# Retimed lookahead for marking the adjacency pieces and for the row-maximum steps within each superblock

A Trainium2 kernel in raw Bass, reviewed for correctness before it was run.

## The reference

~~~python
import numpy as np
import jax
import jax.numpy as jnp
def _softmax(x, axis=-1):
    return jax.nn.softmax(x, axis=axis)
def _gelu(x):
    return jax.nn.gelu(x, approximate=True)
def _silu(x):
    return jax.nn.silu(x)
def _sigmoid(x):
    return jax.nn.sigmoid(x)
def _layernorm(x, axis=-1, eps=1e-5):
    m = jnp.mean(x, axis=axis, keepdims=True)
    v = jnp.var(x, axis=axis, keepdims=True)
    return (x - m) / jnp.sqrt(v + eps)
def _scatter_add(tgt, idx, src, axis=0):
    return tgt.at[idx].add(src)
def _segment_sum(src, seg, n):
    return jax.ops.segment_sum(src, seg, n)
kernel_name = 'mk_adj_resnorm_d1_adj_64_a9d521'
def setup_inputs(seed: int = 0):
    np.random.seed(seed)
    _w = jnp.asarray
    def _rec_inputs():
        import jax
        import jax.numpy as jnp
        _gk = jax.random.key(seed)
        x = -9.806e-05 + 1 * jax.random.normal(jax.random.fold_in(_gk, 1), (8192, 64), jnp.float32)
        _a = jax.random.bernoulli(jax.random.fold_in(_gk, 2), 0.000976562, (8192, 8192))
        adj = _a.astype(jnp.int32)
        return x, adj
    x, adj = _rec_inputs()
    def _L0_gnn_setup():
        import jax, jax.numpy as jnp
        import numpy as np
        ALPHA = 0.2
        NEG_BIG = -9000000000000000.0
        key = jax.random.key(seed)
        k1, k2, k3, k4, k5 = jax.random.split(key, 5)
        N, M, F_in, F_out = (8192, 8192, 64, 64)
        item_embs = jax.random.normal(k1, (N, F_in), dtype=jnp.float32)
        entity_embs = jax.random.normal(k2, (M, F_in), dtype=jnp.float32)
        adj = jax.random.randint(k3, (N, M), 0, 2, dtype=jnp.int32)
        W = jax.random.normal(k4, (F_in, F_out), dtype=jnp.float32)
        a = jax.random.normal(k5, (2 * F_out, 1), dtype=jnp.float32)
        return {'item_embs': item_embs, 'entity_embs': entity_embs, 'adj': adj, 'W': W, 'a': a}
    _L0_gnn_all = _L0_gnn_setup()
    _L0_gnn_in = {k: v for k, v in _L0_gnn_all.items() if k in ('entity_embs', 'W', 'a', )}
    del _L0_gnn_all
    return {
        "x": x,
        "adj": adj,
        "L0_gnn_entity_embs": _L0_gnn_in["entity_embs"],
        "L0_gnn_W": _L0_gnn_in["W"],
        "L0_gnn_a": _L0_gnn_in["a"],
    }
def reference(x, adj, L0_gnn_entity_embs, L0_gnn_W, L0_gnn_a):
    import jax
    import jax.numpy as jnp
    def _L0_gnn_ref(item_embs, entity_embs, adj, W, a):
        import jax, jax.numpy as jnp
        import numpy as np
        ALPHA = 0.2
        NEG_BIG = -9000000000000000.0
        F_out = W.shape[1]
        Wh = item_embs @ W
        We = entity_embs @ W
        a1 = a[:F_out, 0]
        a2 = a[F_out:, 0]
        scores = (Wh @ a1)[:, None] + (We @ a2)[None, :]
        e = jnp.where(scores > 0, scores, ALPHA * scores)
        e = jnp.where(adj > 0, e, NEG_BIG)
        attention = jax.nn.softmax(e, axis=1)
        entity_emb_weighted = attention @ entity_embs
        h_prime = entity_emb_weighted + item_embs
        return jax.nn.elu(h_prime)
    x = _layernorm(x + _L0_gnn_ref(x, L0_gnn_entity_embs, adj, L0_gnn_W, L0_gnn_a), axis=-1)
    return x
_drawn_inputs = setup_inputs
def setup_inputs(seed=0):
    import zlib
    import numpy as np
    out = dict(_drawn_inputs(seed))
    spreads = {}
    factors = {}
    for name, (base, spread) in spreads.items():
        noise = np.random.default_rng([zlib.crc32(name.encode()), seed]).standard_normal(out[name].shape)
        drawn = base * np.exp(spread * noise) if base else spread * noise
        out[name] = jnp.asarray(drawn.astype(out[name].dtype))
    for name, factor in factors.items():
        out[name] = (out[name] * factor).astype(out[name].dtype)
    return out
~~~

## The kernel before

This version passed the check below.

~~~python
import concourse.bass as bass
from concourse import mybir
from contextlib import ExitStack
def gat_resnorm_kernel(
    nc: bass.Bass,
    x: bass.AP,
    adj: bass.AP,
    ent: bass.AP,
    w: bass.AP,
    a: bass.AP,
    out: bass.AP,
):
    fp32 = mybir.dt.float32
    bf16 = mybir.dt.bfloat16
    ALU = mybir.AluOpType
    ACT = mybir.ActivationFunctionType
    AX = mybir.AxisListType
    P = 128
    N, F = x.shape
    M = ent.shape[0]
    SB = 512
    NB = SB // P
    NS = N // SB
    NT = M // P
    NPAIR = NT // 2
    NC = 4
    QC = M // NC
    CT = QC // P
    LH = 2
    LB = NB // LH
    SLOTS = 6
    TURN = 3
    assert TURN * NC % SLOTS == 0 and NS % TURN == 1
    NQ = NC * NB
    G = 32
    LEAD = 4
    ALPHA = 0.2
    BIG = 2.0 ** 53
    EPS = 1e-5
    CREDIT = 4
    NX = 4
    GP = 3
    NGP = NPAIR // CREDIT * GP
    x_rows = x.rearrange("(n p) f -> p n f", p=P)
    out_rows = out.rearrange("(n p) f -> p n f", p=P)
    adj_rows = adj.rearrange("(n p) m -> p n m", p=P)
    ent_tiles = ent.rearrange("(t p) f -> p t f", p=P)
    ctx = ExitStack()
    with ctx:
        def sb(name, shape, dt):
            return ctx.enter_context(nc.sbuf_tensor(name, shape, dt))
        def pb(name, shape, dt):
            return ctx.enter_context(nc.psum_tensor(name, shape, dt))
        def sem(name):
            return ctx.enter_context(nc.semaphore(name))
        marks = [sb(f"marks{i}", [P, NB, QC], bf16) for i in range(SLOTS)]
        v_bcast = sb("v_bcast", [P, M], fp32)
        ent_sb = sb("ent_sb", [P, NT, F], fp32)
        expo = sb("expo", [P, NX, SB], fp32)
        probs = sb("probs", [P, CREDIT, 2, SB], fp32)
        dsum = sb("dsum", [P, 2, SB], fp32)
        w8_bcast = sb("w8_bcast", [P, TURN, SB], fp32)
        hsum = sb("hsum", [P, SB], fp32)
        w8_diag = hsum
        x_sb = sb("x_sb", [P, NB, F], fp32)
        y_a = sb("y_a", [P, NB, F], fp32)
        y_b = sb("y_b", [P, NB, F], fp32)
        d_rows = sb("d_rows", [P, TURN, SB], bf16)
        ident_f = sb("ident_f", [P, P], fp32)
        ident_b = sb("ident_b", [P, P], bf16)
        neg_ident = sb("neg_ident", [P, P], bf16)
        ones_b = sb("ones_b", [P, P], bf16)
        den_sb = sb("den_sb", [2 * G, SB], fp32)
        per_g = sb("per_g", [2 * G, 1], fp32)
        ones_f = sb("ones_f", [P, P], fp32)
        fold = sb("fold", [P, F], fp32)
        v_col = sb("v_col", [P, NT], fp32)
        nv8_col = sb("nv8_col", [P, NT], fp32)
        w_col = sb("w_col", [P, N // P], fp32)
        mean_ent = sb("mean_ent", [P, 1, F], fp32)
        w_cur = sb("w_cur", [P, NB], fp32)
        w8_cur = sb("w8_cur", [P, NB], fp32)
        vmax_part = sb("vmax_part", [P, TURN, NB, NC], fp32)
        junk = sb("junk", [P, QC], bf16)
        g_a = sb("g_a", [P, NB], fp32)
        g_b = sb("g_b", [P, NB], fp32)
        g_c = sb("g_c", [P, NB], fp32)
        d_parts = sb("d_parts", [P, NB, 3], bf16)
        e_a = sb("e_a", [P, NB, 1], fp32)
        e_b = sb("e_b", [P, NB, 1], fp32)
        e_flag = sb("e_flag", [P, NB, 1], fp32)
        e_rstd = sb("e_rstd", [P, NB, 1], fp32)
        zero = sb("zero", [P, 1, 1], fp32)
        minus_half = sb("minus_half", [P, NB, 1], fp32)
        x_all = probs[:, :, :, :].rearrange("p a b n -> p (a b n)").rearrange("p (n f) -> p n f", f=F)
        prod = marks[4][:, :, :].rearrange("p b m -> p (b m)").bitcast(fp32).rearrange("p (n f) -> p n f", f=F)
        early = marks[5][:, :, :].rearrange("p b m -> p (b m)").bitcast(fp32)
        w_in = early[0:F, 0:F]
        wT = early[0:F, 64:64 + F]
        a_in = early[0:F, 128:130]
        a_wide = early[0:F, 256:256 + 2 * P].rearrange("p (c n) -> p c n", c=2)
        wa = early[:, 512:512 + 2 * F].rearrange("p (c o f) -> p c o f", c=2, o=1)
        v_rows = early[0:NT, 768:768 + P]
        mean_w = early[:, 1024:1024 + P]
        exp_ps = [pb(f"exp_ps{i}", [P, SB], fp32) for i in range(LEAD)]
        h_ps = pb("h_ps", [P, SB], fp32)
        epi_ps = pb("epi_ps", [P, NB, P], fp32)
        den_ps = pb("den_ps", [P, SB], fp32)
        misc_ps = epi_ps[:, :, :].rearrange("p b f -> p (b f)")
        adj_loaded = [[sem(f"adj_loaded{i}{h}") for h in range(LH)] for i in range(SLOTS)]
        const_loaded = sem("const_loaded")
        x_all_loaded = sem("x_all_loaded")
        ent_loaded = sem("ent_loaded")
        v_bcast_ps_ready = sem("v_bcast_ps_ready")
        v_bcast_ready = sem("v_bcast_ready")
        x_prod = sem("x_prod")
        pool_const = sem("pool_const")
        pro_dve = sem("pro_dve")
        pro_pe = sem("pro_pe")
        marked = sem("marked")
        maxed = sem("maxed")
        guard_step = sem("guard_step")
        d_rows_ps_ready = sem("d_rows_ps_ready")
        d_rows_ready = sem("d_rows_ready")
        w8_diag_ready = sem("w8_diag_ready")
        w8_ps_ready = sem("w8_ps_ready")
        w8_ready = sem("w8_ready")
        masked = sem("masked")
        expo_ready = sem("expo_ready")
        exp_done = sem("exp_done")
        summed = sem("summed")
        pv_done = sem("pv_done")
        h_copied = sem("h_copied")
        epi_ready = sem("epi_ready")
        epi_step = sem("epi_step")
        elu_exp = sem("elu_exp")
        rstd_ready = sem("rstd_ready")
        x_loaded = sem("x_loaded")
        out_stored = sem("out_stored")
        PRO_WA, PRO_V, PRO_ROWS, PRO_DVE = 5, 7, 8, 12
        NGUARD = 11
        NEPI = 16
        def slot(ph, c):
            return (ph * NC + c) % SLOTS
        def loads_of_slot(k, ph, c):
            return k * (TURN * NC // SLOTS) + (ph * NC + c) // SLOTS + 1
        STEP = NT // NQ
        MARK_AHEAD, MAX_AHEAD = 3, 2
        MARK_T, MAX_T = 1, 3
        GUARD_AT = (NQ - MAX_AHEAD - 1) * STEP + MAX_T + 1
        def step(s, k, ph, n):
            if isinstance(s, int) and (s + 1) * NQ + n >= NS * NQ:
                return None
            k, ph = after(k, ph)
            if n >= NQ:
                k, ph = after(k, ph)
            return k, ph, n % NQ
        def pair_of_gpsimd(pair):
            return pair // CREDIT * GP + min(pair % CREDIT, GP)
        def after(k, ph):
            return (k + (ph + 1) // TURN, (ph + 1) % TURN)
        def superblocks(eng, period):
            period(0, 0, 0, first=True)
            with eng.Fori(0, (NS - 1 - TURN) // TURN) as k:
                for ph in range(1, TURN + 1):
                    period(k * TURN + ph, *after(k, ph - 1))
            for s in range(NS - TURN, NS):
                period(s, s // TURN, s % TURN, last=(s == NS - 1))
        block = ctx.enter_context(nc.Block())
        @block.sync
        def _(sp):
            sp.dma_start(w_in, w).then_inc(const_loaded, 16)
            for c in range(2):
                sp.dma_start(a_in[:, c:c + 1], a[c * F:(c + 1) * F, :]).then_inc(const_loaded, 16)
            sp.dma_start(ent_sb[:, :, :], ent_tiles).then_inc(ent_loaded, 16)
            sp.dma_start(x_all, x_rows).then_inc(x_all_loaded, 16)
            sp.dma_start(x_sb[:, :, :], x_rows[:, 0:NB, :]).then_inc(x_loaded, 16)
            def store(s):
                sp.wait_ge(epi_step, (s + 1) * NEPI)
                sp.dma_start(out_rows[:, bass.ds(s * NB, NB), :], y_b[:, :, :]).then_inc(out_stored, 16)
            with sp.Fori(0, NS - 1) as s:
                store(s)
                sp.dma_start(x_sb[:, :, :], x_rows[:, bass.ds((s + 1) * NB, NB), :]).then_inc(x_loaded, 16)
            store(NS - 1)
            sp.wait_ge(out_stored, 16 * NS)
        @block.gpsimd
        def _(pool):
            def load(s, ph, c):
                for h in range(LH):
                    pool.dma_start(marks[slot(ph, c)][:, h * LB:(h + 1) * LB, :],
                                   adj_rows[:, bass.ds(s * NB + h * LB, LB), c * QC:(c + 1) * QC])\
                        .then_inc(adj_loaded[slot(ph, c)][h], 16)
            pool.memset(ident_f[:, :], 0.0).then_inc(pool_const, 1)
            pool.wait_ge(pool_const, 1)
            pool.affine_select(out=ident_f[:, :], in_=ident_f[:, :], compare_op=ALU.not_equal, fill=1.0,
                               base=0, pattern=[[-1, P]], channel_multiplier=1).then_inc(pool_const, 1)
            pool.memset(ones_f[:, :], 1.0).then_inc(pool_const, 1)
            pool.memset(mean_w, 1.0 / M).then_inc(pool_const, 1)
            pool.memset(ones_b[:, :], 1.0).then_inc(pool_const, 1)
            pool.memset(minus_half[:, :, :], -0.5).then_inc(pool_const, 1)
            pool.memset(per_g[:, :], 1.0 / G).then_inc(pool_const, 1)
            pool.memset(zero[:, :, :], 0.0).then_inc(pool_const, 1)
            pool.memset(d_rows[:, :, :], 0.0).then_inc(pool_const, 1)
            pool.wait_ge(ent_loaded, 16)
            for c in range(NC):
                load(0, 0, c)
            pool.wait_ge(pro_dve, PRO_WA)
            pool.wait_ge(x_all_loaded, 16)
            pool.tensor_tensor(x_all, x_all, wa[:, 0, :, :].broadcast_to([P, N // P, F]), ALU.mult)\
                .then_inc(x_prod, 1)
            pool.wait_ge(pro_dve, PRO_V)
            load(1, 1, 0)
            pool.wait_ge(pro_dve, PRO_DVE)
            pool.wait_ge(pro_pe, 4)
            load(1, 1, 1)
            def period(s, k, ph, first=False, last=False):
                _, ph1 = after(k, ph)
                _, ph2 = after(k, ph1)
                for pair in range(NPAIR):
                    if pair % CREDIT < GP:
                        n = s * NGP + pair_of_gpsimd(pair)
                        pool.wait_ge(exp_done, (s * NPAIR + pair + 1) * 2 + NX)
                        if pair == 0:
                            if not first:
                                pool.wait_ge(epi_ready, s)
                            pool.tensor_tensor(dsum[:, :, :], probs[:, 0, :, :],
                                               zero[:, :, :].broadcast_to([P, 2, SB]), ALU.add)\
                                .then_inc(summed, 1)
                        else:
                            pool.wait_ge(summed, n + GP)
                            pool.tensor_tensor(dsum[:, :, :], dsum[:, :, :], probs[:, pair % CREDIT, :, :],
                                               ALU.add).then_inc(summed, 1)
                    if pair == 6 and not last:
                        pool.wait_ge(masked, s * NT + CT)
                        load(s + 1, ph1, 2)
                    if pair == 14 and not last:
                        pool.wait_ge(masked, s * NT + 2 * CT)
                        load(s + 1, ph1, 3)
                    if pair == 22 and not last and not (isinstance(s, int) and s == NS - 2):
                        pool.wait_ge(masked, s * NT + 3 * CT)
                        load(s + 2, ph2, 0)
                    if pair == 30 and not last and not (isinstance(s, int) and s == NS - 2):
                        pool.wait_ge(masked, s * NT + 4 * CT)
                        load(s + 2, ph2, 1)
                    if pair == 12 and not first:
                        pool.wait_ge(epi_step, (s - 1) * NEPI + NEPI - 1)
                        pool.tensor_tensor(e_rstd[:, :, :], e_a[:, :, :], minus_half[:, :, :],
                                           ALU.pow).then_inc(rstd_ready, 1)
            pool.sem_inc(summed, GP)
            superblocks(pool, period)
            pool.wait_ge(epi_step, (NS - 1) * NEPI + NEPI - 1)
            pool.tensor_tensor(e_rstd[:, :, :], e_a[:, :, :], minus_half[:, :, :],
                               ALU.pow).then_inc(rstd_ready, 1)
        @block.scalar
        def _(act):
            def mark(k, ph, q):
                c, b = divmod(q, NB)
                if b % LB == 0:
                    act.wait_ge(adj_loaded[slot(ph, c)][b // LB], loads_of_slot(k, ph, c) * 16)
                piece = marks[slot(ph, c)][:, b, :]
                nc.scalar.activation(piece, piece, ACT.Relu, scale=-BIG, bias=BIG).then_inc(marked, 1)
            def copy_d_rows(s, ph):
                act.wait_ge(d_rows_ps_ready, s + 1)
                nc.scalar.activation(d_rows[0:3, ph, :], misc_ps[0:3, :], ACT.Copy).then_inc(d_rows_ready, 1)
            def diag_w8(s):
                act.wait_ge(guard_step, s * NGUARD + 6)
                for b in range(NB):
                    ins = nc.scalar.activation(w8_diag[:, b * P:(b + 1) * P], ident_f[:, :], ACT.Copy,
                                               scale=w8_cur[:, b:b + 1])
                ins.then_inc(w8_diag_ready, 1)
            def copy_w8(s, ph):
                act.wait_ge(w8_ps_ready, s + 1)
                nc.scalar.activation(w8_bcast[:, ph, :], misc_ps[:, :], ACT.Copy).then_inc(w8_ready, 1)
            def copy_h(s):
                act.wait_ge(pv_done, (s + 1) * NPAIR + CREDIT)
                nc.scalar.activation(den_sb[:, :], den_ps[0:2 * G, :], ACT.Copy)
                nc.scalar.activation(hsum[:, :], h_ps[:, :], ACT.Copy).then_inc(h_copied, 1)
            def exp_of_h(s):
                act.wait_ge(epi_step, s * NEPI + 8)
                nc.scalar.activation(y_b[:, :, :], y_b[:, :, :], ACT.Exp).then_inc(elu_exp, 1)
            def period(s, k, ph, first=False, last=False):
                k1, ph1 = after(k, ph)
                for t in range(NT):
                    g = s * NT + t
                    act.wait_ge(expo_ready, g + 1)
                    if t % 2 == 0:
                        act.wait_ge(pv_done, s * NPAIR + t // 2 + 1)
                        if t // 2 % CREDIT < GP:
                            act.wait_ge(summed, s * NGP + pair_of_gpsimd(t // 2) + 1)
                    nc.scalar.activation(probs[:, t // 2 % CREDIT, t % 2, :], expo[:, t % NX, :], ACT.Exp,
                                         bias=v_col[:, t:t + 1]).then_inc(exp_done, 1)
                    if t == 2 and not first:
                        copy_h(s - 1)
                    if t == 18 and not first:
                        exp_of_h(s - 1)
                    if t % STEP == MARK_T and step(s, k, ph, MARK_AHEAD + t // STEP):
                        mark(*step(s, k, ph, MARK_AHEAD + t // STEP))
                    if not last:
                        if t == GUARD_AT + 1:
                            copy_d_rows(s + 1, ph1)
                            diag_w8(s + 1)
                        if t == GUARD_AT + 3:
                            copy_w8(s + 1, ph1)
            act.sem_inc(exp_done, NX)
            for c in range(NC):
                for q in range(c * NB, (c + 1) * NB):
                    mark(0, 0, q)
                for m in range(c * NB, (c + 1) * NB):
                    act.wait_ge(v_bcast_ps_ready, m + 1)
                    nc.scalar.activation(v_bcast[:, m * SB:(m + 1) * SB], exp_ps[m % LEAD][:, :], ACT.Copy)\
                        .then_inc(v_bcast_ready, 1)
            act.wait_ge(pool_const, 9)
            copy_d_rows(0, 0)
            diag_w8(0)
            copy_w8(0, 0)
            for q in range(MARK_AHEAD):
                mark(0, 1, q)
            superblocks(act, period)
            copy_h(NS - 1)
            exp_of_h(NS - 1)
        @block.vector
        def _(dve):
            def chained(ins, semaphore, count):
                ins.then_inc(semaphore, 1)
                dve.wait_ge(semaphore, count)
            dve.wait_ge(pool_const, 9)
            nc.vector.tensor_copy(ident_b[:, :], ident_f[:, :]).then_inc(pro_dve, 1)
            nc.vector.tensor_scalar(neg_ident[:, :], ident_f[:, :], -1.0, None, ALU.mult).then_inc(pro_dve, 1)
            dve.wait_ge(const_loaded, 48)
            for c in range(2):
                ins = nc.vector.tensor_scalar(a_wide[:, c, :], ones_f[0:F, :], a_in[:, c:c + 1], None, ALU.mult)
            ins.then_inc(pro_dve, 1)
            dve.wait_ge(pro_pe, 1)
            nc.vector.tensor_copy(wT, misc_ps[0:F, 0:F]).then_inc(pro_dve, 1)
            dve.wait_ge(pro_pe, 2)
            chained(nc.vector.tensor_copy(wa[:, :, 0, :],
                                          misc_ps[:, 128:128 + 2 * F].rearrange("p (c f) -> p c f", c=2)),
                    pro_dve, 5)
            dve.wait_ge(ent_loaded, 16)
            chained(nc.vector.tensor_tensor(prod, ent_sb[:, :, :], wa[:, 1, :, :].broadcast_to([P, NT, F]), ALU.mult),
                    pro_dve, 6)
            chained(nc.vector.tensor_reduce(v_col[:, :], prod, AX.X, ALU.add), pro_dve, 7)
            dve.wait_ge(pro_pe, 3)
            nc.vector.tensor_copy(v_rows, epi_ps[0:NT, 0, :]).then_inc(pro_dve, 1)
            nc.vector.tensor_scalar(nv8_col[:, :], v_col[:, :], -(1.0 - ALPHA), None, ALU.mult).then_inc(pro_dve, 1)
            nc.vector.tensor_tensor(fold[:, :], ident_f[:, 0:F], ident_f[:, F:2 * F], ALU.add).then_inc(pro_dve, 1)
            def w_and_mean():
                dve.wait_ge(x_prod, 1)
                nc.vector.tensor_reduce(w_col[:, :], x_all, AX.X, ALU.add).then_inc(pro_dve, 1)
                dve.wait_ge(pro_pe, 4)
                chained(nc.vector.tensor_copy(mean_ent[:, 0, :], epi_ps[:, 1, 0:F]), pro_dve, PRO_DVE)
            def row_max(ph, q):
                c, b = divmod(q, NB)
                nc.vector.tensor_tensor_reduce(out=junk[:, :], in0=v_bcast[:, c * QC:(c + 1) * QC],
                                               in1=marks[slot(ph, c)][:, b, :], scale=1.0,
                                               scalar=-3.0e38, op0=ALU.subtract, op1=ALU.max,
                                               accum_out=vmax_part[:, ph, b, c:c + 1]).then_inc(maxed, 1)
            def guard(s, ph):
                n = s * NGUARD
                dve.wait_ge(maxed, (s + 1) * NQ)
                nc.vector.tensor_reduce(g_a[:, :], vmax_part[:, ph, :, :], AX.X, ALU.max).then_inc(guard_step, 1)
                chained(nc.vector.tensor_copy(w_cur[:, :], w_col[:, bass.ds(s * NB, NB)]), guard_step, n + 2)
                chained(nc.vector.tensor_tensor(g_b[:, :], g_a[:, :], w_cur[:, :], ALU.add), guard_step, n + 3)
                chained(nc.vector.scalar_tensor_tensor(out=g_a[:, :], in0=g_b[:, :], scalar=ALPHA, in1=g_b[:, :],
                                                       op0=ALU.mult, op1=ALU.max), guard_step, n + 4)
                chained(nc.vector.scalar_tensor_tensor(out=g_b[:, :], in0=w_cur[:, :], scalar=ALPHA, in1=g_a[:, :],
                                                       op0=ALU.mult, op1=ALU.subtract), guard_step, n + 5)
                chained(nc.vector.tensor_scalar(w8_cur[:, :], w_cur[:, :], 1.0 - ALPHA, None, ALU.mult),
                        guard_step, n + 6)
                chained(nc.vector.tensor_copy(d_parts[:, :, 0], g_b[:, :]), guard_step, n + 7)
                chained(nc.vector.tensor_tensor(g_a[:, :], g_b[:, :], d_parts[:, :, 0], ALU.subtract),
                        guard_step, n + 8)
                chained(nc.vector.tensor_copy(d_parts[:, :, 1], g_a[:, :]), guard_step, n + 9)
                chained(nc.vector.tensor_tensor(g_c[:, :], g_a[:, :], d_parts[:, :, 1], ALU.subtract),
                        guard_step, n + 10)
                chained(nc.vector.tensor_copy(d_parts[:, :, 2], g_c[:, :]), guard_step, n + 11)
            def wide(col):
                return col.broadcast_to([P, NB, F])
            def end_a(s):
                n = s * NEPI
                h, den = epi_ps[:, :, 0:F], epi_ps[:, :, F:F + 1]
                dve.wait_ge(epi_ready, s + 1)
                chained(nc.vector.tensor_scalar(e_flag[:, :, :], den, 0.0, None, ALU.is_equal), epi_step, n + 1)
                chained(nc.vector.tensor_tensor(e_a[:, :, :], den, e_flag[:, :, :], ALU.add), epi_step, n + 2)
                chained(nc.vector.reciprocal(e_b[:, :, :], e_a[:, :, :]), epi_step, n + 3)
                nc.vector.tensor_tensor(y_a[:, :, :], h, wide(e_b[:, :, :]), ALU.mult).then_inc(epi_step, 1)
                if not (isinstance(s, int) and s == 0):
                    dve.wait_ge(out_stored, s * 16)
                chained(nc.vector.tensor_tensor(y_b[:, :, :], mean_ent[:, :, :].broadcast_to([P, NB, F]),
                                                wide(e_flag[:, :, :]), ALU.mult), epi_step, n + 5)
                chained(nc.vector.tensor_tensor(y_a[:, :, :], y_a[:, :, :], y_b[:, :, :], ALU.add), epi_step, n + 6)
                dve.wait_ge(x_loaded, (s + 1) * 16)
                chained(nc.vector.tensor_tensor(y_a[:, :, :], y_a[:, :, :], x_sb[:, :, :], ALU.add), epi_step, n + 7)
                chained(nc.vector.tensor_scalar(y_b[:, :, :], y_a[:, :, :], 0.0, None, ALU.min), epi_step, n + 8)
            def end_b(s):
                n = s * NEPI
                dve.wait_ge(elu_exp, s + 1)
                chained(nc.vector.scalar_tensor_tensor(out=y_a[:, :, :], in0=y_a[:, :, :], scalar=0.0,
                                                       in1=y_b[:, :, :], op0=ALU.max, op1=ALU.add), epi_step, n + 9)
                chained(nc.vector.scalar_tensor_tensor(out=y_a[:, :, :], in0=y_a[:, :, :], scalar=-1.0,
                                                       in1=x_sb[:, :, :], op0=ALU.add, op1=ALU.add), epi_step, n + 10)
                chained(nc.vector.tensor_reduce(e_a[:, :, 0], y_a[:, :, :], AX.X, ALU.add), epi_step, n + 11)
                chained(nc.vector.scalar_tensor_tensor(out=y_a[:, :, :], in0=wide(e_a[:, :, :]), scalar=-1.0 / F,
                                                       in1=y_a[:, :, :], op0=ALU.mult, op1=ALU.add), epi_step, n + 12)
                chained(nc.vector.tensor_tensor(y_b[:, :, :], y_a[:, :, :], y_a[:, :, :], ALU.mult), epi_step, n + 13)
                chained(nc.vector.tensor_reduce(e_b[:, :, 0], y_b[:, :, :], AX.X, ALU.add), epi_step, n + 14)
                chained(nc.vector.tensor_scalar(e_a[:, :, :], e_b[:, :, :], 1.0 / F, EPS, ALU.mult, ALU.add),
                        epi_step, n + 15)
            def end_c(s):
                n = s * NEPI
                dve.wait_ge(rstd_ready, s + 1)
                nc.vector.tensor_tensor(y_b[:, :, :], y_a[:, :, :], wide(e_rstd[:, :, :]), ALU.mult)\
                    .then_inc(epi_step, 1)
            def period(s, k, ph, first=False, last=False):
                k1, ph1 = after(k, ph)
                for t in range(NT):
                    g = s * NT + t
                    if t == 0:
                        dve.wait_ge(w8_ready, s + 1)
                    n = MAX_AHEAD + t // STEP
                    maximum = step(s, k, ph, n) if t % STEP == MAX_T else None
                    if maximum:
                        dve.wait_ge(marked, (s + 1) * NQ + n + 1)
                        dve.wait_ge(maxed, (s + 1) * NQ + n)
                    dve.wait_ge(masked, g + 1)
                    dve.wait_ge(exp_done, g + 1)
                    nc.vector.scalar_tensor_tensor(out=expo[:, t % NX, :], in0=w8_bcast[:, ph, :],
                                                   scalar=nv8_col[:, t:t + 1], in1=exp_ps[t % LEAD][:, :],
                                                   op0=ALU.max, op1=ALU.add).then_inc(expo_ready, 1)
                    if maximum:
                        row_max(*maximum[1:])
                    if not first:
                        if t == 12:
                            end_a(s - 1)
                        if t == 20:
                            end_b(s - 1)
                        if t == 28:
                            end_c(s - 1)
                    if not last and t == GUARD_AT:
                        guard(s + 1, ph1)
            for n in range(NQ + MAX_AHEAD):
                if n % NB == 0 and n < NQ:
                    dve.wait_ge(v_bcast_ready, n + NB)
                dve.wait_ge(marked, n + 1)
                if n:
                    dve.wait_ge(maxed, n)
                row_max(n // NQ, n % NQ)
                if n == NQ - NB:
                    w_and_mean()
                if n == NQ - 1:
                    guard(0, 0)
            superblocks(dve, period)
            end_a(NS - 1)
            end_b(NS - 1)
            end_c(NS - 1)
        @block.tensor
        def _(pe):
            pe.wait_ge(pool_const, 9)
            pe.wait_ge(const_loaded, 48)
            nc.tensor.matmul(misc_ps[0:F, 0:F], w_in, ident_f[0:F, 0:F], start=True, stop=True).then_inc(pro_pe, 1)
            pe.wait_ge(pro_dve, 4)
            for c in range(2):
                mm = nc.tensor.matmul(misc_ps[:, 128 + c * F:128 + (c + 1) * F], a_wide[:, c, :], wT,
                                      start=True, stop=True)
            mm.then_inc(pro_pe, 1)
            pe.wait_ge(pro_dve, 7)
            nc.tensor.matmul(epi_ps[0:NT, 0, :], v_col[:, :], ident_f[:, :], start=True, stop=True)\
                .then_inc(pro_pe, 1)
            pe.wait_ge(pro_dve, PRO_ROWS)
            for t in range(NT):
                m = t // NB
                if t % NB == 0 and m >= LEAD:
                    pe.wait_ge(v_bcast_ready, m - LEAD + 1)
                mm = nc.tensor.matmul(exp_ps[m % LEAD][:, t % NB * P:(t % NB + 1) * P],
                                      ident_f[0:NT, t:t + 1].broadcast_to([NT, P]), v_rows,
                                      start=True, stop=True)
                if t % NB == NB - 1:
                    mm.then_inc(v_bcast_ps_ready, 1)
            for t in range(NT):
                mm = nc.tensor.matmul(epi_ps[:, 1, 0:F], mean_w, ent_sb[:, t, :], start=(t == 0), stop=(t == NT - 1))
            mm.then_inc(pro_pe, 1)
            def mask(s, ph, t, wait=True):
                if wait:
                    pe.wait_ge(expo_ready, s * NT + t - LEAD + 1)
                if t == 0:
                    pe.wait_ge(d_rows_ready, s + 1)
                bank = exp_ps[t % LEAD]
                nc.tensor.matmul(bank[:, :], ones_b[:, :], d_rows[:, ph, :], start=True, stop=True,
                                 skip_group_check=True)
                for b in range(NB):
                    mm = nc.tensor.matmul(bank[:, b * P:(b + 1) * P], marks[slot(ph, t // CT)][:, b, t % CT * P:(t % CT + 1) * P],
                                          neg_ident[:, :], start=False, stop=True,
                                          skip_group_check=True)
                mm.then_inc(masked, 1)
            def weighted(s, pair):
                pe.wait_ge(exp_done, (s * NPAIR + pair + 1) * 2 + NX)
                for i in range(2):
                    mm = nc.tensor.matmul(h_ps[i * F:(i + 1) * F, :], ent_sb[:, 2 * pair + i, :],
                                          probs[:, pair % CREDIT, i, :], start=(pair == 0), stop=(pair == NPAIR - 1),
                                          skip_group_check=True)
                if pair % CREDIT >= GP:
                    for i in range(2):
                        mm = nc.tensor.matmul(den_ps[i * G:(i + 1) * G, :], ones_f[:, 0:G],
                                              probs[:, pair % CREDIT, i, :], start=(pair == GP),
                                              stop=(pair == NPAIR - 1), skip_group_check=True)
                mm.then_inc(pv_done, 1)
            def guard_rows(s):
                pe.wait_ge(guard_step, s * NGUARD + 11)
                if not (isinstance(s, int) and s == 0):
                    pe.wait_ge(w8_ready, s)
                for b in range(NB):
                    mm = nc.tensor.matmul(misc_ps[0:3, b * P:(b + 1) * P], d_parts[:, b, :], ident_b[:, :],
                                          start=True, stop=True)
                mm.then_inc(d_rows_ps_ready, 1)
            def guard_w8(s):
                pe.wait_ge(d_rows_ready, s + 1)
                pe.wait_ge(w8_diag_ready, s + 1)
                nc.tensor.matmul(misc_ps[:, :], ones_f[:, :], w8_diag[:, :], start=True, stop=True)\
                    .then_inc(w8_ps_ready, 1)
            def turn(s):
                pe.wait_ge(h_copied, s + 1)
                pe.wait_ge(summed, (s + 1) * NGP + GP)
                if not (isinstance(s, int) and s == 0):
                    pe.wait_ge(epi_step, s * NEPI)
                for b in range(NB):
                    nc.tensor.matmul(epi_ps[:, b, 0:F], hsum[:, b * P:(b + 1) * P], fold[:, :],
                                     start=True, stop=True)
                    for i in range(2):
                        nc.tensor.matmul(epi_ps[:, b, F:F + 1], dsum[:, i, b * P:(b + 1) * P],
                                              ones_f[:, 0:1], start=(i == 0), stop=False)
                    mm = nc.tensor.matmul(epi_ps[:, b, F:F + 1], den_sb[:, b * P:(b + 1) * P], per_g[:, :],
                                          start=False, stop=True)
                mm.then_inc(epi_ready, 1)
            def period(s, k, ph, first=False, last=False):
                k1, ph1 = after(k, ph)
                for t in range(NT):
                    if t + LEAD < NT:
                        mask(s, ph, t + LEAD)
                    elif not last:
                        mask(s + 1, ph1, t + LEAD - NT)
                    if t == 1 and not first:
                        weighted(s - 1, NPAIR - 1)
                    if t % 2 == 1 and t > 1:
                        if t == 3 and not first:
                            pe.wait_ge(h_copied, s)
                        weighted(s, t // 2 - 1)
                    if t == 5 and not first:
                        turn(s - 1)
                    if not last and t == GUARD_AT + 1:
                        guard_rows(s + 1)
                    if not last and t == GUARD_AT + 2:
                        guard_w8(s + 1)
            pe.sem_inc(pv_done, CREDIT)
            pe.wait_ge(pro_dve, PRO_DVE)
            guard_rows(0)
            guard_w8(0)
            pe.wait_ge(v_bcast_ready, NT // NB)
            for t in range(LEAD):
                mask(0, 0, t, wait=False)
            superblocks(pe, period)
            weighted(NS - 1, NPAIR - 1)
            turn(NS - 1)
_INS = ["x", "adj", "L0_gnn_entity_embs", "L0_gnn_W", "L0_gnn_a"]
def kernel(**inputs):
    import numpy as _np
    import concourse.bacc as _bacc
    from concourse import mybir as _mybir
    from concourse.bass_utils import run_bass_kernel_spmd as _run
    nc = _bacc.Bacc("TRN2", target_bir_lowering=False, num_devices=1)
    arrays, args = {}, []
    for name in _INS:
        a = _np.ascontiguousarray(inputs[name])
        arrays[f"in_{name}_dram"] = a
        args.append(nc.dram_tensor(f"in_{name}_dram", a.shape, _mybir.dt.from_np(a.dtype), kind="ExternalInput").ap())
    shape = tuple(inputs["x"].shape)
    out = nc.dram_tensor("out_0_dram", shape, _mybir.dt.float32, kind="ExternalOutput").ap()
    gat_resnorm_kernel(nc, *args, out)
    r = _run(nc, [arrays], core_ids=[0])
    return r.results[0]["out_0_dram"]
~~~

## The change

Marking on the Scalar engine and the row maxima on the Vector engine run ahead of the superblock that consumes them. This version shortens both distances by one piece, so the prologue marks two pieces and reduces one piece of superblock 1 instead of three and two. It also marks on the first tile of each four-tile step. `GUARD_AT` is derived from these constants, so the guard chain for the next superblock follows its last row maximum automatically.

~~~diff
--- before.py
+++ after.py
@@ -144,10 +144,10 @@
             return (ph * NC + c) % SLOTS
         def loads_of_slot(k, ph, c):
             return k * (TURN * NC // SLOTS) + (ph * NC + c) // SLOTS + 1
         STEP = NT // NQ
-        MARK_AHEAD, MAX_AHEAD = 3, 2
-        MARK_T, MAX_T = 1, 3
+        MARK_AHEAD, MAX_AHEAD = 2, 1
+        MARK_T, MAX_T = 0, 3
         GUARD_AT = (NQ - MAX_AHEAD - 1) * STEP + MAX_T + 1
         def step(s, k, ph, n):
             if isinstance(s, int) and (s + 1) * NQ + n >= NS * NQ:
                 return None
~~~

## The check

The check is the build for the chip, then a run in the instruction-level simulator with its race detector on. The run must end, and the outputs must be finite and agree with the reference within bounds. The ways it can end:

A. it passes
B. a data race: two accesses to the same memory (SBUF, PSUM or DRAM) that nothing orders, a PSUM bank conflict among them
C. a semaphore race: a wait that different increments can meet, or an increment or clear that is not ordered with a wait and can change what the wait sees
D. deadlock or hang: instructions wait on each other for ever, whether the build finds the cycle, the simulator stops, or the run times out
E. NaN or inf turns up in an output or on the way
F. wrong values: finite, but they differ from the reference by more than the check allows
G. a read of memory that was never written or still holds another tile's data, or an access out of bounds
H. the build refuses the kernel: no space, an operand or instruction that the hardware rules do not allow, or a check of the builder such as low-precision accumulation
I. the chip stops the program with an error

## The review, before the run

Constants: `NT`=64, `NQ`=16, `STEP`=4, `LEAD`=4, `NS`=16. The derived value `GUARD_AT = (NQ - MAX_AHEAD - 1) * STEP + MAX_T + 1` moves from 13·4+4 = 56 to 14·4+4 = 60. Everything hung on `GUARD_AT` shifts by four tiles, so that comes first.

**Guard chain against the mask lookahead (least trusted).**
- At trip t the PE stream first runs `mask(s, ph, t + LEAD)`. From t = 60 it runs `mask(s + 1, ph1, t + LEAD - NT)`.
- At t = 60 this is tile 0 of the next superblock, which executes `pe.wait_ge(d_rows_ready, s + 1)` with the next superblock's index. In period 0 that means `d_rows_ready >= 2`.
- The only increments come from `copy_d_rows`. The prologue's `copy_d_rows(0, 0)` gives 1.
- The second comes from `copy_d_rows(1, 1)`, on ACT at t = `GUARD_AT + 1` = 61. It first does `act.wait_ge(d_rows_ps_ready, s + 1)`, which is `>= 2`.
- The second increment of `d_rows_ps_ready` comes from `guard_rows(1)`. That sits in the PE stream at `t == GUARD_AT + 1`, which is also 61.
- PE is therefore blocked at trip 60 on a value that needs its own trip 61. Waits hold the engine's in-order stream, so nothing can step over this one.
- Before the change, `guard_rows` sat at 57 and `guard_w8` at 58, ahead of the mask at 60. The placement needs `GUARD_AT + 1 < NT - LEAD`, which is 61 < 60 now.

**Do the other engines reach this point cleanly in period 0?**
- PE at t = 60 first needs `expo_ready >= 61`. Masks through tile 63 were issued by t = 59, so DVE can produce this.
- DVE at t = 59 runs row maximum n = 1+14 = 15. `guard(1)` at t = 60 waits for `maxed >= 32`: 17 from the prologue plus 15 at t = 3…59. This is met.
- DVE then finishes t = 61 to 63 as far as `exp_done` allows, with the ACT credit `NX` = 4. In period 1 it would need `w8_ready >= 2`.
- ACT exponentiates tile 61 and stops in `copy_d_rows`. `exp_done` stops, so Pool stops too. `sync` waits on `epi_step`.
- No other engine increments `d_rows_ps_ready`, so the stop is permanent, in the first superblock.

**Could something fail earlier?**
- `marked`: the prologue gives 16+2 = 18. At t = 3 DVE needs 16+1+1 = 18 for n = 1. At t = 63 it needs 33, and the mark of n = 16 at t = 56 supplies it.
- `maxed`: the wait at t = 3 needs 17 and the prologue supplies 17. `junk` stays ordered between row maxima.
- Load waits inside `mark`: the prologue covers b = 0 and 1, which take the half-0 wait. The period opens at n = 2, b = 2, where `b % LB == 0` takes the half-1 wait. Safe.
- Loads against marks: chunk 2 of the next superblock loads at pair 6 (t = 12) and is marked from t = 24. Chunk 3 loads at pair 14 (t = 28) and is marked from t = 40. Chunk 0 of the one after loads at pair 22 (t = 44) and is marked at t = 56. All are later than before.
- Slot reuse: loads still wait on `masked`. The row maxima of the overwritten chunk precede the guard of its own superblock, which precedes its masks. Safe.
- `prod` and `early` aliases in `marks[4]` and `marks[5]`: the load waits on `PRO_V`, `PRO_DVE` and `pro_pe` are untouched.
- `misc_ps`, `epi_ps`, `d_rows` and `w8_bcast` rotate by `TURN` or keep their waits. No new sharing is reached before the stop.
- Shapes, dtypes, allocations and numerics are unchanged, so nothing new for the build to refuse.
- `GUARD_AT + 3` = 63 still falls inside the trip range, so no step is silently dropped.

Chances: A 2%, B 2%, C 1%, D 93%, E 0.5%, F 0.5%, G 0.5%, H 0.5%, I 0%.

Forecast: D.

## The result

The version deadlocked.

~~~text
DeadlockException: Deadlock detected!
simulate(): machine quiescent with 38 timeline(s) still parked — deadlock:
  core 0 I-11497: parked on SemWait { wait: SyncWait { sync_type: semaphore, id: 136, ant_name: Some("epi_step"), wait_mode: sem_ge_reg, wait_value: None, wait_reg: Some("SP_tmp_65") }, receive_overhead_ns: 0 }
  core 0 I-11623: parked on SemWait { wait: SyncWait { sync_type: semaphore, id: 128, ant_name: Some("w8_ready"), wait_mode: sem_ge_reg, wait_value: None, wait_reg: Some("DVE_tmp_4225") }, receive_overhead_ns: 11 }
  core 0 I-1739: parked on SemWait { wait: SyncWait { sync_type: semaphore, id: 124, ant_name: Some("d_rows_ps_ready"), wait_mode: sem_ge_imm, wait_value: Some(2), wait_reg: None }, receive_overhead_ns: 8 }
  core 0 I-1741: parked on DeviceAcquire { device: Engine { engine: Activation, component: WAIT_STAGE }, role: OTHER, parts: DeviceParts { mask: 65535, mode: 0 } }
  core 0 I-1742: parked on DeviceAcquire { device: Engine { engine: Activation, component: WAIT_STAGE }, role: OTHER, parts: DeviceParts { mask: 65535, mode: 0 } }
  core 0 I-1743: parked on DeviceAcquire { device: Engine { engine: Activation, component: WAIT_STAGE }, role: OTHER, parts: DeviceParts { mask: 65535, mode: 0 } }
  core 0 I-1744: parked on DeviceAcquire { device: Engine { engine: Activation, component: WAIT_STAGE }, role: OTHER, parts: DeviceParts { mask: 65535, mode: 0 } }
  core 0 I-1746: parked on DeviceAcquire { device: Engine { engine: Activation, component: WAIT_STAGE }, role: OTHER, parts: DeviceParts { mask: 65535, mode: 0 } }
  core 0 I-222: parked on SemWait { wait: SyncWait { sync_type: semaphore, id: 131, ant_name: Some("exp_done"), wait_mode: sem_ge_reg, wait_value: None, wait_reg: Some("Pool_tmp_219") }, receive_overhead_ns: 8 }
  core 0 I-7277: parked on DeviceAcquire { device: Engine { engine: PE, component: WAIT_STAGE }, role: OTHER, parts: DeviceParts { mask: 65535, mode: 0 } }
  core 0 I-7277: parked on SemWait { wait: SyncWait { sync_type: semaphore, id: 125, ant_name: Some("d_rows_ready"), wait_mode: sem_ge_imm, wait_value: Some(2), wait_reg: None }, receive_overhead_ns: 29 }
  core 0 I-7278: parked on DeviceAcquire { device: Engine { engine: PE, component: WAIT_STAGE }, role: OTHER, parts: DeviceParts { mask: 65535, mode: 0 } }
  core 0 I-7279: parked on DeviceAcquire { device: Engine { engine: PE, component: WAIT_STAGE }, role: OTHER, parts: DeviceParts { mask: 65535, mode: 0 } }
  core 0 I-7280: parked on DeviceAcquire { device: Engine { engine: PE, component: WAIT_STAGE }, role: OTHER, parts: DeviceParts { mask: 65535, mode: 0 } }
[cut]
~~~

## The repair

A later version passed the same check. Against the failing version:

~~~diff
--- before.py
+++ after.py
@@ -38,7 +38,13 @@
     BIG = 2.0 ** 53
     EPS = 1e-5
     CREDIT = 4
-    NX = 4
+    NX = 8
+    XP, XO = 8, 6
+    NXT = NT // XP
+    ND = NT - NXT
+    RELU_AHEAD, ADD_AHEAD = 4, 1
+    FREE = NX + 1
+    assert ND % NX == 0 and ND % LEAD == 0
     GP = 3
     NGP = NPAIR // CREDIT * GP
     x_rows = x.rearrange("(n p) f -> p n f", p=P)
@@ -57,6 +63,7 @@
         v_bcast = sb("v_bcast", [P, M], fp32)
         ent_sb = sb("ent_sb", [P, NT, F], fp32)
         expo = sb("expo", [P, NX, SB], fp32)
+        relu_x = sb("relu_x", [P, SB], fp32)
         probs = sb("probs", [P, CREDIT, 2, SB], fp32)
         dsum = sb("dsum", [P, 2, SB], fp32)
         w8_bcast = sb("w8_bcast", [P, TURN, SB], fp32)
@@ -76,6 +83,8 @@
         fold = sb("fold", [P, F], fp32)
         v_col = sb("v_col", [P, NT], fp32)
         nv8_col = sb("nv8_col", [P, NT], fp32)
+        v8_col = sb("v8_col", [P, NT], fp32)
+        v2_col = sb("v2_col", [P, NT], fp32)
         w_col = sb("w_col", [P, N // P], fp32)
         mean_ent = sb("mean_ent", [P, 1, F], fp32)
         w_cur = sb("w_cur", [P, NB], fp32)
@@ -103,6 +112,7 @@
         v_rows = early[0:NT, 768:768 + P]
         mean_w = early[:, 1024:1024 + P]
         exp_ps = [pb(f"exp_ps{i}", [P, SB], fp32) for i in range(LEAD)]
+        exp_x_ps = pb("exp_x_ps", [P, SB], fp32)
         h_ps = pb("h_ps", [P, SB], fp32)
         epi_ps = pb("epi_ps", [P, NB, P], fp32)
         den_ps = pb("den_ps", [P, SB], fp32)
@@ -127,6 +137,8 @@
         w8_ready = sem("w8_ready")
         masked = sem("masked")
         expo_ready = sem("expo_ready")
+        relu_ready = sem("relu_ready")
+        x_exp_ready = sem("x_exp_ready")
         exp_done = sem("exp_done")
         summed = sem("summed")
         pv_done = sem("pv_done")
@@ -145,8 +157,8 @@
         def loads_of_slot(k, ph, c):
             return k * (TURN * NC // SLOTS) + (ph * NC + c) // SLOTS + 1
         STEP = NT // NQ
-        MARK_AHEAD, MAX_AHEAD = 2, 1
-        MARK_T, MAX_T = 0, 3
+        MARK_AHEAD, MAX_AHEAD = 3, 1
+        MARK_T, MAX_T = 1, 0
         GUARD_AT = (NQ - MAX_AHEAD - 1) * STEP + MAX_T + 1
         def step(s, k, ph, n):
             if isinstance(s, int) and (s + 1) * NQ + n >= NS * NQ:
@@ -155,6 +167,16 @@
             if n >= NQ:
                 k, ph = after(k, ph)
             return k, ph, n % NQ
+        def without_dve(t):
+            return t % XP == XO
+        def dve_tile(t):
+            return t - (t + XP - 1 - XO) // XP
+        def back(t, n):
+            d = 0
+            while n:
+                d += 1
+                n -= not without_dve(t - d)
+            return d
         def pair_of_gpsimd(pair):
             return pair // CREDIT * GP + min(pair % CREDIT, GP)
         def after(k, ph):
@@ -219,7 +241,7 @@
                 for pair in range(NPAIR):
                     if pair % CREDIT < GP:
                         n = s * NGP + pair_of_gpsimd(pair)
-                        pool.wait_ge(exp_done, (s * NPAIR + pair + 1) * 2 + NX)
+                        pool.wait_ge(exp_done, (s * NPAIR + pair + 1) * 2 + FREE)
                         if pair == 0:
                             if not first:
                                 pool.wait_ge(epi_ready, s)
@@ -282,17 +304,26 @@
                 k1, ph1 = after(k, ph)
                 for t in range(NT):
                     g = s * NT + t
-                    act.wait_ge(expo_ready, g + 1)
+                    if without_dve(t):
+                        act.wait_ge(x_exp_ready, s * NXT + t // XP + 1)
+                        exponents, bias = exp_x_ps[:, :], v2_col
+                    else:
+                        act.wait_ge(expo_ready, s * ND + dve_tile(t) + 1)
+                        exponents, bias = expo[:, dve_tile(t) % NX, :], v_col
                     if t % 2 == 0:
                         act.wait_ge(pv_done, s * NPAIR + t // 2 + 1)
                         if t // 2 % CREDIT < GP:
                             act.wait_ge(summed, s * NGP + pair_of_gpsimd(t // 2) + 1)
-                    nc.scalar.activation(probs[:, t // 2 % CREDIT, t % 2, :], expo[:, t % NX, :], ACT.Exp,
-                                         bias=v_col[:, t:t + 1]).then_inc(exp_done, 1)
+                    nc.scalar.activation(probs[:, t // 2 % CREDIT, t % 2, :], exponents, ACT.Exp,
+                                         bias=bias[:, t:t + 1]).then_inc(exp_done, 1)
                     if t == 2 and not first:
                         copy_h(s - 1)
                     if t == 18 and not first:
                         exp_of_h(s - 1)
+                    if without_dve(t + RELU_AHEAD) and t + RELU_AHEAD < NT:
+                        nc.scalar.activation(relu_x[:, :], w8_bcast[:, ph, :], ACT.Relu,
+                                             bias=v8_col[:, t + RELU_AHEAD:t + RELU_AHEAD + 1])\
+                            .then_inc(relu_ready, 1)
                     if t % STEP == MARK_T and step(s, k, ph, MARK_AHEAD + t // STEP):
                         mark(*step(s, k, ph, MARK_AHEAD + t // STEP))
                     if not last:
@@ -301,7 +332,7 @@
                             diag_w8(s + 1)
                         if t == GUARD_AT + 3:
                             copy_w8(s + 1, ph1)
-            act.sem_inc(exp_done, NX)
+            act.sem_inc(exp_done, FREE)
             for c in range(NC):
                 for q in range(c * NB, (c + 1) * NB):
                     mark(0, 0, q)
@@ -342,6 +373,8 @@
             chained(nc.vector.tensor_reduce(v_col[:, :], prod, AX.X, ALU.add), pro_dve, 7)
             dve.wait_ge(pro_pe, 3)
             nc.vector.tensor_copy(v_rows, epi_ps[0:NT, 0, :]).then_inc(pro_dve, 1)
+            nc.vector.tensor_scalar(v8_col[:, :], v_col[:, :], 1.0 - ALPHA, None, ALU.mult)
+            nc.vector.tensor_scalar(v2_col[:, :], v_col[:, :], ALPHA, None, ALU.mult)
             nc.vector.tensor_scalar(nv8_col[:, :], v_col[:, :], -(1.0 - ALPHA), None, ALU.mult).then_inc(pro_dve, 1)
             nc.vector.tensor_tensor(fold[:, :], ident_f[:, 0:F], ident_f[:, F:2 * F], ALU.add).then_inc(pro_dve, 1)
             def w_and_mean():
@@ -422,11 +455,13 @@
                     if maximum:
                         dve.wait_ge(marked, (s + 1) * NQ + n + 1)
                         dve.wait_ge(maxed, (s + 1) * NQ + n)
-                    dve.wait_ge(masked, g + 1)
-                    dve.wait_ge(exp_done, g + 1)
-                    nc.vector.scalar_tensor_tensor(out=expo[:, t % NX, :], in0=w8_bcast[:, ph, :],
-                                                   scalar=nv8_col[:, t:t + 1], in1=exp_ps[t % LEAD][:, :],
-                                                   op0=ALU.max, op1=ALU.add).then_inc(expo_ready, 1)
+                    if not without_dve(t):
+                        dve.wait_ge(masked, g + 1)
+                        dve.wait_ge(exp_done, g - back(t, NX) + 1 + FREE)
+                        nc.vector.scalar_tensor_tensor(out=expo[:, dve_tile(t) % NX, :], in0=w8_bcast[:, ph, :],
+                                                       scalar=nv8_col[:, t:t + 1],
+                                                       in1=exp_ps[dve_tile(t) % LEAD][:, :],
+                                                       op0=ALU.max, op1=ALU.add).then_inc(expo_ready, 1)
                     if maximum:
                         row_max(*maximum[1:])
                     if not first:
@@ -480,11 +515,14 @@
                 mm = nc.tensor.matmul(epi_ps[:, 1, 0:F], mean_w, ent_sb[:, t, :], start=(t == 0), stop=(t == NT - 1))
             mm.then_inc(pro_pe, 1)
             def mask(s, ph, t, wait=True):
-                if wait:
-                    pe.wait_ge(expo_ready, s * NT + t - LEAD + 1)
+                if without_dve(t):
+                    if wait and not (isinstance(s, int) and s == 0 and t < XP):
+                        pe.wait_ge(exp_done, s * NT + t - XP + 1 + FREE)
+                elif wait:
+                    pe.wait_ge(expo_ready, s * ND + dve_tile(t) - LEAD + 1)
                 if t == 0:
                     pe.wait_ge(d_rows_ready, s + 1)
-                bank = exp_ps[t % LEAD]
+                bank = exp_x_ps if without_dve(t) else exp_ps[dve_tile(t) % LEAD]
                 nc.tensor.matmul(bank[:, :], ones_b[:, :], d_rows[:, ph, :], start=True, stop=True,
                                  skip_group_check=True)
                 for b in range(NB):
@@ -492,8 +530,12 @@
                                           neg_ident[:, :], start=False, stop=True,
                                           skip_group_check=True)
                 mm.then_inc(masked, 1)
+            def add_relu(s, t):
+                pe.wait_ge(relu_ready, s * NXT + t // XP + 1)
+                nc.tensor.matmul(exp_x_ps[:, :], ident_f[:, :], relu_x[:, :], start=False, stop=True,
+                                 skip_group_check=True).then_inc(x_exp_ready, 1)
             def weighted(s, pair):
-                pe.wait_ge(exp_done, (s * NPAIR + pair + 1) * 2 + NX)
+                pe.wait_ge(exp_done, (s * NPAIR + pair + 1) * 2 + FREE)
                 for i in range(2):
                     mm = nc.tensor.matmul(h_ps[i * F:(i + 1) * F, :], ent_sb[:, 2 * pair + i, :],
                                           probs[:, pair % CREDIT, i, :], start=(pair == 0), stop=(pair == NPAIR - 1),
@@ -544,6 +586,8 @@
                         if t == 3 and not first:
                             pe.wait_ge(h_copied, s)
                         weighted(s, t // 2 - 1)
+                    if without_dve(t + ADD_AHEAD) and t + ADD_AHEAD < NT:
+                        add_relu(s, t + ADD_AHEAD)
                     if t == 5 and not first:
                         turn(s - 1)
                     if not last and t == GUARD_AT + 1:
~~~

## Which parts matter

Each of these was run through the same check:

- only the part of the repair at lines 41 to 60 (from `NX = 4`) of the failing version: deadlocked, as before
- only the part of the repair at lines 79 to 130 (from `w_col = sb("w_col", [P, N // P], fp32)`) of the failing version: deadlocked, as before
- the repair without its part at lines 285 to 296 (from `act.wait_ge(expo_ready, g + 1)`) of the failing version: produced NaN or inf ("NonfiniteError: dt.float32@expo_set+3072:[[4096, 128], [1, 512]]_acted has 2 nonfinite elements, 0.0030517578125%")
- the repair without its part at lines 304 to 429 (from `act.sem_inc(exp_done, NX)`) of the failing version: read memory that it had not written, or went out of bounds ("RuntimeError: Attempt to read data for sbuf tensor v8_col (id: 34) accessed memory that's uninitialized")
- the repair without its part at lines 483 to 547 (from `if wait:`) of the failing version: failed with a data race ("RaceCondition: Single-core race (core 0) / READ(probs) without proper synchronization with prior op WRITE(probs) which is Activation instruction #43, but this READ is only synchronized with Activation instructions through #42. / Prior Instruction I-1542 : ACT Activation wait:S[expo_ready]>=2 out=[dt.float32@probs_set+512:[[4096, 128], [1, 512]]] in=[dt.float32@expo_set+512:[[4096, 128], [1, 512]], dt.float32@v_col_set+1:[[64, 128], [1, 1]], 1, 0] func=ActivationFunctionType.Exp  update:S[exp_done]++1")

## Why

**The fault.** `GUARD_AT = (NQ - MAX_AHEAD - 1) * STEP + MAX_T + 1` takes its value from the edited constants. With `NQ` = 16 and `STEP` = 4 it was 13·4+3+1 = 56. With `MAX_AHEAD` = 1 and `MAX_T` = 3 it is 14·4+3+1 = 60.

On the Tensor engine, the top of trip 60 issues `mask(s + 1, ph1, t + LEAD - NT)`, which is tile 0 of the next superblock. That call contains `pe.wait_ge(d_rows_ready, s + 1)`. The Tensor call that the supply passes through, `guard_rows(s + 1)`, stands at `t == GUARD_AT + 1`, now trip 61. In code order the waiter comes first and the holder second, on one in-order engine.

**The order of events in superblock 0.**
- Vector runs its guard at trip 60. It needs `maxed` at 32 and gets 17 from the prologue plus 15 from t = 3 to 59.
- Tensor parks at trip 60 on `d_rows_ready` >= 2. The prologue gave 1. This is I-7277, with the instructions behind it held in the wait stage.
- Scalar finishes tile 61 and enters `copy_d_rows(1, 1)`. It parks on `d_rows_ps_ready` >= 2 (I-1739). Only `guard_rows` raises that semaphore, and its second call, `guard_rows(1)`, lies behind the parked mask.
- `exp_done` stops at 4 + 62 = 66. Vector's tile 63 needs 64, so Vector leaves superblock 0 and parks on `w8_ready`.
- Pool's pair 30 needs 62 + 4 = 66 and passes. Pool then parks in the next period, where pair 0 needs 70.
- Sync parks on `epi_step`, which Vector raises only later in that period.

So Tensor waits for Scalar's copy, and Scalar waits for a Tensor instruction that follows Tensor's own wait.

**The repair.** `MAX_T` goes from 3 to 0 while `MAX_AHEAD` stays 1, so `GUARD_AT` is 14·4+0+1 = 57. `guard_rows` then sits at trip 58, ahead of the mask at trip 60. `maxed` still reaches 32 in time: 17 plus 15 from t = 0 to 56. This is a cure, because the supplier now precedes the waiter.

`MARK_AHEAD` and `MARK_T` do not enter `GUARD_AT`. The rest of the diff, which gives one tile in eight its own path through `relu_x`, `exp_x_ps` and `FREE`, is a separate redesign. The wait on `d_rows_ready` in `mask` is unchanged by it.

**What the runs decide.** Two parts applied alone, the sizes from `NX = 4` and the new columns, bank and semaphores, still deadlocked, so neither is enough. The part with the constants was not run alone.

The three runs that leave a part out say nothing about the cycle, because each stops before trip 60:
- The race names the write of tile 1 of superblock 0 (`v_col_set+1`, immediate wait `expo_ready` >= 2).
- The first read of `v8_col` in code order is at t = 2, because `RELU_AHEAD` is 4.
- Without Scalar's part nothing raises `relu_ready`, so Tensor stalls in `add_relu` at t = 5, long before trip 60.

Those failures are half-applied redesign, not the original fault.

**Smallest repair, not run:** `MAX_T = 0` alone, or `MAX_AHEAD` back to 2. The mask precedes `guard_rows` within a trip, so `GUARD_AT + 1` must be below `NT - LEAD` = 60. With `MAX_AHEAD` = 1 that allows `MAX_T` of 0 or 1. The evidence does not settle whether either edit alone passes the whole check.

## On a chip

The same program would hang on a chip in its first superblock, because the wait can be met only after instructions behind it on the same engine have run. This rests on the code and on the Trainium skill: "Debugging Trainium Hangs" lists an unsatisfiable set of semaphore waits as a cause of hangs, and "TensorE: Matmul & The Clock Gate" says matmuls start and complete in program order, so `guard_rows` cannot overtake the parked mask. It was not run on a chip.

## The review in hindsight

The review was right on both the outcome and the cause. The deciding step was to recompute `GUARD_AT` as 60 and place its dependents in Tensor's code order: "PE is therefore blocked at trip 60 on a value that needs its own trip 61."

It also stated the bound `GUARD_AT + 1 < NT - LEAD`, which the repair meets with 58 < 60. It checked that Vector's guard could still run, so the cycle was known to lie between Tensor and Scalar and not in `maxed`. Its waits match the tool's: `d_rows_ready` at 2, `d_rows_ps_ready` at 2, and Vector on `w8_ready`.

"`exp_done` stops, so Pool stops too" is correct but not counted out. At 66 Pool passes pair 30 and parks only in the next period, which agrees with its register-valued wait in the message. Nothing in the forecast depended on that.

## What to carry to other kernels

When a lookahead constant changes, recompute every position derived from it and list, per engine, the trips at which the dependent calls now fall. Then place each wait against the call that starts its supply in the same engine's stream, including the order inside one trip. A chain that leaves an engine and comes back through another closes into a deadlock once its starting call slides behind the wait it feeds. Here a four-tile shift was enough, although every increment count still balanced.
